# A change to a kernel

A Trainium2 kernel in raw Bass. Each change is traced through the code before it is run; then its result is given, and at the end why.

## The kernel

This version passes the check below. Parts that the changes do not touch are left out, as marked.

~~~python
from contextlib import ExitStack
import concourse.bass as bass
import numpy as np
from concourse import mybir
P = 128
class Steps:
    def __init__(self):
        self.value_of = {}
        self.counts = {}
        self.queues = {}
    def engine(self, name, own_sem):
        queue = []
        self.queues[name] = queue
        def do(emit, needs=(), mark=None, sem=None):
            at = own_sem if sem is None else sem
            by = 1 if sem is None else 16
# ... lines 17 to 23 left out
    def emit(self, name, engine):
        seen = {}
        for needs, emit, sem, by in self.queues[name]:
            for need in needs:
                at, value = self.value_of[need]
                if seen.get(at, 0) < value:
                    engine.wait_ge(at, value)
                    seen[at] = value
            ins = emit(engine)
            if sem is not None:
                ins.then_inc(sem, by)
def weight_columns(d, a, ed, sh1, sh2, e, h1, h2, out):
    k = d // P
    return {
        "wd": (P, (k, a)), "wt": (ed + 1, (a,)), "wf_node": (a, (a,)), "wf_time": (a, (a,)), "wu": (a + 1, (d,)),
        "w1": (P, (k, sh1)), "w2": (P, (k, sh2)), "w3": (P, (out,)), "we1": (P, (e, k, h1)), "we2": (P, (e, h2)),
        "we3": (P, (e // 2, out)), "b3": (e + 1, (out,)), "wg": (P, (k, e)), "bg": (1, (e,)),
        "b_d": (a, (1,)), "b_f": (a, (1,)), "b_1": (P, (k,)), "b_2": (P, (1,)), "b_e1": (P, (e,)), "b_e2": (P, (e // 2,)),
    }
def gnn_ffn(nc, x, src_t, attr_t, weights, dims, out):
    f32, bf16, i32 = mybir.dt.float32, mybir.dt.bfloat16, mybir.dt.int32
    ALU, ACT, AX = mybir.AluOpType, mybir.ActivationFunctionType, mybir.AxisListType
    N, D = x.shape
    ET = src_t.shape[1]
    D, A, ED, SH1, SH2, E_, H1, H2, OUT = dims
    NT = -(-N // P)
    TG = 5
    EG = ET // TG
    assert TG * NT <= 512 and ET % TG == 0
    LG = 3
    NL = -(-EG // LG)
# ... lines 55 to 64 stand in the diff
    TN = 4
    NG = -(-NT // TN)
    K = D // P
    assert (A, D, H1, H2, E_, SH1, SH2, OUT) == (64, 256, 128, 64, 4, 256, 128, 256)
# ... lines 69 to 75 stand in the diff
            return ctx.enter_context(nc.sbuf_tensor(name, shape, dt))
        def sem(name):
            return ctx.enter_context(nc.semaphore(name))
        s_pe, s_dve, s_act, s_pool = sem("s_pe"), sem("s_dve"), sem("s_act"), sem("s_pool")
        s_w, s_src, s_zero_tail, s_zero_ends = sem("s_w"), sem("s_src"), sem("s_zero_tail"), sem("s_zero_ends")
# ... lines 81 to 86 stand in the diff
        s_xln_in = [sem(f"s_xln_in{i}") for i in range(2)]
        s_out = [sem(f"s_out{i}") for i in range(2)]
        w_all = sb("w_all", list(weights.shape), f32)
        views, at = {}, 0
        for name, (used, shape) in weight_columns(*dims).items():
            free = int(np.prod(shape))
            v = w_all[0:used, at:at + free]
            at += free
            if len(shape) > 1:
# ... lines 96 to 98 left out
        wd, wf_node, wf_time = views["wd"], views["wf_node"], views["wf_time"]
# ... lines 100 to 105 left out
        b_d, b_f, b_1, b_2 = views["b_d"], views["b_f"], views["b_1"], views["b_2"]
        b_e1, b_e2 = views["b_e1"], views["b_e2"]
        iota_row = sb("iota_row", [P, P], f32)
        iota_col = sb("iota_col", [P, 1], f32)
        iota_bf = sb("iota_bf", [P, P], bf16)
        iota_wide = sb("iota_wide", [P, P, CL * R], bf16)
        ident = sb("ident", [P, P], f32)
        before = sb("before", [P, P], bf16)
        notbefore = sb("notbefore", [P, P], bf16)
        ones_bf = sb("ones_bf", [P, P], bf16)
        ones = sb("ones", [P, P], f32)
        eps_col = sb("eps_col", [P, 1], f32)
# ... lines 118 to 126 stand in the diff
            free = int(np.prod(shape))
            words = free if dt != bf16 else (free + 1) // 2
            a = arena[0:partitions, top[0]:top[0] + words]
            top[0] += words
            assert top[0] <= ARENA, top[0]
            if dt != f32:
                a = a.bitcast(dt)[:, 0:free]
            if len(shape) == 1:
                return a
            names = "abcd"[:len(shape)]
            return a.rearrange(f"p ({' '.join(names)}) -> p {' '.join(names)}",
                               **dict(zip(names[1:], shape[1:])))
        src_i = carve([ET], i32)
        hi = carve([ET], bf16)
        lo = carve([ET], bf16)
        thr = carve([NT], f32)
        ge_count = carve([NT + 1], f32)
        tot = carve([NT + 1], f32)
        n_i = carve([NT], i32)
        c_i = carve([NT], i32)
        n_chunks = carve([NT], f32)
        end_chunk = carve([NT], f32)
# ... lines 149 to 170 stand in the diff
        xn_a = carve([TN, D], f32)
# ... lines 172 to 193 stand in the diff
        x1 = [carve([TN, D], f32) for _ in range(2)]
        xn = carve([TN, D], f32)
        stat = carve([TN, 6], f32)
        mv = carve([TN, 2], f32)
        var_eps = carve([TN], f32)
        minus_half = carve([TN], f32)
        rs = carve([TN], f32)
        yt = carve([K, TN * P], f32)
        h1 = carve([K, TN * P], f32)
# ... lines 203 to 208 left out
        ge = carve([TN, E_], f32)
        sel1 = carve([TN, E_], f32)
        sel2 = carve([TN, E_], f32)
        sc = carve([TN, E_], f32)
        m1 = carve([TN], f32)
        m2 = carve([TN], f32)
        mt = carve([TN], f32)
        wa = carve([TN], f32)
        wb = carve([TN], f32)
        w5 = carve([TN, E_ + 1], f32)
# ... lines 219 to 224 stand in the diff
        pe = steps.engine("pe", s_pe)
        dve = steps.engine("dve", s_dve)
        act = steps.engine("act", s_act)
        pool = steps.engine("pool", s_pool)
        def b3d(a, n, m):
            return a.unsqueeze(2).to_broadcast([a.shape[0], n, m])
        def b3r(a, n, m):
            return a.unsqueeze(1).to_broadcast([a.shape[0], n, m])
        sp(lambda e: e.dma_start(src_i, src_t), mark="src", sem=s_src)
        sp(lambda e: e.dma_start(w_all[:], weights), mark="weights", sem=s_w)
        def load_attr(n):
            first, m = n * LG, min(LG, EG - n * LG)
            needs = [("feat", (n - NA) * LG + LG - 1)] if n >= NA else ["attr_ones"]
            sp(lambda e: e.dma_start(attr[n % NA][0:ED, 0:m * TG * P],
                                     attr_t[:, first * TG * P:(first + m) * TG * P]),
               needs, ("attr", n), s_attr[n % NA])
        dve(lambda e: e.memset(sums_all[:], 0.0), mark="zeros")
        for a in attr:
            dve(lambda e, a=a: e.memset(a[ED:ED + 1, :], 1.0), mark=("attr_ones_", id(a)))
        dve(lambda e: e.memset(ones_bf[:], 1.0), mark="attr_ones")
# ... lines 245 to 252 stand in the diff
                              allow_small_or_imprecise_dtypes=True))
        pool(lambda e: e.iota(iota_bf[:], pattern=[[1, P]], base=0, channel_multiplier=0,
                              allow_small_or_imprecise_dtypes=True))
        pool(lambda e: e.iota(iota_col[:], pattern=[[0, 1]], base=0, channel_multiplier=1,
# ... lines 257 to 332 stand in the diff
            return [("scattered", g - NP)] if g >= NP else []
        def bucket_onehot(g):
            dve(lambda e: e.tensor_tensor(onehot[g % 2], b3r(iota_bf[:, 0:NT], TG, NT), b3d(hi[:, g * TG:(g + 1) * TG], TG, NT), ALU.is_equal),
                [("counted", g - 2)] if g >= 2 else ["hi"], ("onehot", g))
        def features(g):
# ... lines 338 to 346 stand in the diff
                   (), ("places", g) if i == TG - 2 else None)
            dve(lambda e: e.tensor_tensor(picked, places3, hot_g, ALU.mult), [("places", g)] + ([("pos", g - 1)] if g else []), ("picked", g))
            def reduce_places(e):
                with nc.allow_low_precision(reason="one whole number below 2^24 and zeros: exact"):
                    return e.tensor_reduce(pos[g % NP], picked, AX.X, ALU.add)
            dve(reduce_places, [("picked", g)] + free(g), ("pos", g))
        def count_group(g):
            hot_g = onehot[g % 2]
            pe(lambda e: e.matmul(places, notbefore[:], hot_g.rearrange("p j b -> p (j b)"), start=False, stop=True, skip_group_check=True), [("picked", g)])
            for i in range(1, TG):
                pe(lambda e, i=i: e.matmul(places3[:, 0:i, :], ones_bf[:], b3r(hot_g[:, i, :], i, NT), start=False, stop=True, skip_group_check=True),
                   (), ("counted", g) if i == TG - 1 else None)
        def part_high(g):
            q = pay[g % NP]
            act(lambda e: e.activation(q[:, :, 0:A], feat_ps(g), ACT.Relu), [("feat", g)] + free(g), ("high", g))
            act(lambda e: e.activation(q[:, :, LO], lo[:, g * TG:(g + 1) * TG], ACT.Copy), ["lo"], ("lo", g))
            dve(lambda e: e.scalar_tensor_tensor(rest[g % 2], feat_ps(g), 0.0, q[:, :, 0:A], ALU.max, ALU.subtract),
                [("high", g)] + ([("low", g - 2)] if g >= 2 else []), ("rest", g))
        def part_mid(g):
            act(lambda e: e.activation(pay[g % NP][:, :, MID:MID + A], rest[g % 2], ACT.Copy), [("rest", g)], ("mid", g))
        def part_low(g):
            q = pay[g % NP]
            dve(lambda e: e.tensor_tensor(q[:, :, LOW:LOW + A], rest[g % 2], q[:, :, MID:MID + A], ALU.subtract),
# ... lines 370 to 380 stand in the diff
        BEHIND = max(lag for lag, _ in edge_stages)
        def node_first(a):
            n, w = nt[a], nt[a] * P
# ... lines 384 to 390 stand in the diff
                    sp(lambda e: e.dma_start(xg[0:rows[a][-1], full, :], xb[full * P:, :]), needs, ("x_part", a), s_x[a % 2])
                steps.value_of[("x", a)] = steps.value_of[("x_part" if full < n else "x_full", a)]
            def stats():
                for t in range(n):
                    dve(lambda e, t=t: e.bn_stats(stat_a[:, t, :], xg[:, t, :]), [("x", a)], ("stat_a", a, t))
                for t in range(n):
                    dve(lambda e, t=t: e.bn_aggr(mv_a[:, t, :], stat_a[:, t, :]), [("stat_a", a, t)] + ([("xn_a", a - 1)] if a else []), ("mv_a", a, t))
            def root():
                act(lambda e: e.activation(sd_a[:, 0:n], mv_a[:, 0:n, 1], ACT.Sqrt, bias=eps_col[:]), [("mv_a", a, n - 1)], ("sd_a", a))
            def normed():
                dve(lambda e: e.reciprocal(rs_a[:, 0:n], sd_a[:, 0:n]), [("sd_a", a)], ("rs_a", a))
                for t in range(n):
                    dve(lambda e, t=t: e.tensor_scalar(xn_a[:, t, :], xg[:, t, :], mv_a[:, t, 0:1], rs_a[:, t:t + 1], ALU.subtract, ALU.mult),
                        [("rs_a", a)] + ([("xt_ps", a - 1), ("xs_a", a - 1)] if a else []), ("xn_a", a) if t == n - 1 else None)
                dve(lambda e: e.tensor_tensor(xs_a[:, 0:n, :], xg[:, 0:n, :], xn_a[:, 0:n, :], ALU.add),
                    [("xn_a", a)] + ([("x_ln", a - 1)] if a else []), ("xs_a", a))
                sp(lambda e: e.dma_start(x_ln[a * P:(a + 1) * P, 0:n * D], xs_a[:, 0:n, :].rearrange("p t d -> p (t d)")),
                   [("xs_a", a)], ("x_ln", a), s_xln[a % 2])
            def transposes():
                for k in range(K):
                    for t in range(n):
                        pe(lambda e, k=k, t=t: e.transpose(bank[3 + k][:, t * P:(t + 1) * P], xn_a[:, t, k * P:(k + 1) * P], ident[:]),
                           [("xn_a", a)] + ([("xt_a", a - 1)] if a else []), ("xt_ps", a) if (k, t) == (K - 1, n - 1) else None)
            def evacuate():
                for k in range(K):
                    act(lambda e, k=k: e.activation(xt_a[:, k, 0:w], bank[3 + k][:, 0:w], ACT.Copy),
                        [("xt_ps", a)], ("xt_a", a) if k == K - 1 else None)
# ... lines 418 to 437 stand in the diff
                    stage(g - lag)
            if g % LG == 0 and g and g // LG + NA - 1 < NL:
# ... lines 440 to 488 stand in the diff
        dve(lambda e: e.memset(fused[A:A + 1, :], 1.0), mark="fused_one")
        def half(i, t):
            return bank[i[t // 2]][:, (t % 2) * D:(t % 2 + 1) * D]
        def prev(name, g, back=1):
# ... lines 493 to 499 stand in the diff
            dve(lambda e: e.tensor_scalar(cnt[:, 0:n], s3[:, :, A], 1.0, None, ALU.max), [summed], ("cnt", g))
            dve(lambda e: e.reciprocal(rcnt[:, 0:n], cnt[:, 0:n]), [("cnt", g)], ("rcnt", g))
            dve(lambda e: e.tensor_tensor(ntf[:, 0:n, :], s3[:, :, 0:A], b3d(rcnt[:, 0:n], n, A), ALU.mult),
                [("rcnt", g)] + prev("ntf_ps", g), ("ntf", g))
        def light_mean_t(g):
            n = nt[g]
            for t in range(n):
                pe(lambda e, t=t: e.transpose(bank[BS][0:A, t * P:(t + 1) * P], ntf[:, t, :], ident[:]),
                   [("ntf", g)] + prev("pre", g), ("ntf_ps", g) if t == n - 1 else None)
            act(lambda e: e.activation(ntf_t[:, 0:n * P], bank[BS][0:A, 0:n * P], ACT.Copy), [("ntf_ps", g)], ("ntf_t", g))
# ... lines 510 to 517 stand in the diff
            xq = x1[g % 2]
            for t in range(n):
                pe(lambda e, t=t: e.matmul(half(BX, t), fused[:, t * P:(t + 1) * P], wu, start=True, stop=True),
                   [("fused", g), "fused_one"] + prev("yt", g), ("up", g) if t == n - 1 else None)
            for t in range(0, n, 2):
                m = min(2, n - t)
                dve(lambda e, t=t, m=m: e.tensor_tensor(xq[:, t:t + m, :].rearrange("p t d -> p (t d)"), xs[g % 2][:, t:t + m, :].rearrange("p t d -> p (t d)"),
                                                        bank[BX[t // 2]][:, 0:m * D], ALU.add),
                    [("up", g), ("xs", g)] + prev("o", g, 2), ("x1", g) if t + 2 >= n else ("x1a", g))
            for t in range(n):
                dve(lambda e, t=t: e.bn_stats(stat[:, t, :], xq[:, t, :]), [("x1", g)], ("stat", g, t))
            for t in range(n):
                dve(lambda e, t=t: e.bn_aggr(mv[:, t, :], stat[:, t, :]), [("stat", g, t)] + prev("xn", g), ("mv", g, t))
            dve(lambda e: e.tensor_scalar(var_eps[:, 0:n], mv[:, 0:n, 1], EPS, None, ALU.add), [("mv", g, n - 1)], ("var_eps", g))
            pool(lambda e: e.tensor_tensor(rs[:, 0:n], var_eps[:, 0:n], minus_half[:, 0:n], ALU.pow), [("var_eps", g), "minus_half"] + prev("xn", g), ("rs", g))
            for t in range(n):
                dve(lambda e, t=t: e.tensor_scalar(xn[:, t, :], xq[:, t, :], mv[:, t, 0:1], rs[:, t:t + 1], ALU.subtract, ALU.mult),
                    [("rs", g)] + prev("y_ps", g), ("xn", g) if t == n - 1 else None)
        def light_y_t(g):
            n = nt[g]
            for k in range(K):
                for t in range(n):
                    pe(lambda e, k=k, t=t: e.transpose(bank[BX[k]][:, t * P:(t + 1) * P], xn[:, t, k * P:(k + 1) * P], ident[:]),
# ... lines 541 to 543 left out
        def light_gate(g):
            n = nt[g]
            gp = bank[BG][:, 0:n * E_]
            for t in range(n):
                at = gp[:, t * E_:(t + 1) * E_]
# ... lines 549 to 556 left out
        def light_top2(g):
            n = nt[g]
            last = [("ge", g)]
            at = [0]
# ... lines 561 to 640 left out
        def finish(g):
# ... lines 642 to 648 left out
            r0 = g * TN * P
# ... lines 650 to 674 left out
        def wait_outputs(e):
            for g in range(max(0, NG - 2), NG):
                at, value = steps.value_of[("stored", g)]
                e.wait_ge(at, value)
        with nc.Block() as block:
            @block.sync
            def _(e):
# ... lines 682 to 684 left out
            def _(e):
                steps.emit("pe", e)
            @block.vector
            def _(e):
                steps.emit("dve", e)
            @block.scalar
            def _(e):
                steps.emit("act", e)
            @block.gpsimd
            def _(e):
                steps.emit("pool", e)
def kernel(**inputs):
# ... lines 697 to 707 left out
    attr = np.zeros((ed, tiles * P), np.float32)
# ... lines 709 to 713 left out
    e, _, h1 = ew1.shape
    h2 = ew2.shape[2]
    parts = {
# ... lines 717 to 729 left out
    weights = np.zeros((P, sum(int(np.prod(shape)) for _, shape in columns.values())), np.float32)
    at = 0
# ... lines 732 to 738 left out
    for name, v in given:
        v = np.ascontiguousarray(v)
        arrays[f"in_{name}"] = v
        args.append(nc.dram_tensor(f"in_{name}", v.shape, mybir.dt.from_np(v.dtype), kind="ExternalInput").ap())
    args.append(nc.dram_tensor("out_rows", (n, d), mybir.dt.float32, kind="ExternalOutput").ap())
    gnn_ffn(nc, *args[:-1], dims, args[-1])
    return run_bass_kernel_spmd(nc, [arrays], core_ids=[0]).results[0]["out_rows"]
~~~

## The check

Each version is built for the chip and then run in the instruction-level simulator with its race detector on. The run must end, and the outputs must be finite and agree with the reference within bounds. A version can fail by a data race, a semaphore race, a deadlock, NaN or inf, wrong values, a read of memory that it has not written, or a refusal by the build. The simulator fills memory that was never written with NaN and refuses most reads of bytes that still belong to an earlier tile.

## Change 1, to the kernel above

~~~diff
--- before.py
+++ after.py
@@ -55,10 +55,18 @@
     R = 2
     CH = R * P
     SH = CH.bit_length() - 1
-    NCH = ET * P // CH + NT
     CL = 8
-    NCL = -(-NCH // CL)
-    NCH = NCL * CL
+    SHARES = (45, 35, 20)
+    cuts = [0]
+    for share in SHARES[:-1]:
+        cuts.append(cuts[-1] + max(LG, EG * share // 100 // LG * LG))
+    cuts.append(EG)
+    parts = [(cuts[k], cuts[k + 1]) for k in range(len(SHARES))]
+    part_of = [k for k, (g0, g1) in enumerate(parts) for _ in range(g0, g1)]
+    loads = [-(-((g1 - g0) * TG * P // CH + NT) // CL) for g0, g1 in parts]
+    n_ch = [n * CL for n in loads]
+    offs_at = [sum(n_ch[:k]) for k in range(len(parts))]
+    PT = max(g1 - g0 for g0, g1 in parts) * TG
     ONE, MID, LOW, LO, ROW = A, A + 1, 2 * A + 1, 3 * A + 1, 3 * A + 2
     SW = A + 1
     Z = 64
@@ -69,7 +77,8 @@
     EPS = 1e-5
     nt = [min(TN, NT - TN * g) for g in range(NG)]
     rows = [[min(P, N - (TN * g + t) * P) for t in range(nt[g])] for g in range(NG)]
-    table = nc.dram_tensor("table", (NCH * CH, ROW), bf16, kind="Internal").ap()
+    tables = [nc.dram_tensor(f"table{k}", (n * CH, ROW), bf16, kind="Internal").ap() for k, n in enumerate(n_ch)]
+    fused_dram = nc.dram_tensor("fused_node", (NG * A, TN * P), f32, kind="Internal").ap()
     x_ln = nc.dram_tensor("x_ln", (NG * P, TN * D), f32, kind="Internal").ap()
     with ExitStack() as ctx:
         def sb(name, shape, dt):
@@ -81,6 +90,8 @@
         NA, NP, NTB = 3, 6, 3
         s_attr = [sem(f"s_attr{i}") for i in range(NA)]
         s_scatter = [sem(f"s_scatter{i}") for i in range(NP)]
+        s_fused = [sem(f"s_fused{i}") for i in range(2)]
+        s_fused_in = [sem(f"s_fused_in{i}") for i in range(2)]
         s_table = [sem(f"s_table{i}") for i in range(NTB)]
         s_x = [sem(f"s_x{i}") for i in range(2)]
         s_xln = [sem(f"s_xln{i}") for i in range(2)]
@@ -118,9 +129,8 @@
         first_rank = sb("first_rank", [P, E_], f32)
         sums_all = sb("sums", [P, max(NT * SW, Z * ROW // 2)], f32)
         sums = sums_all[:, 0:NT * SW]
-        fused_node = sb("fused_node", [A, NG * TN * P], f32)
-        offs = sb("offs", [1, NCH], i32)
-        ARENA = 26500
+        offs = sb("offs", [1, sum(n_ch)], i32)
+        ARENA = 39000
         arena = sb("arena", [P, ARENA], f32)
         top = [0]
         def carve(shape, dt, partitions=P):
@@ -149,22 +159,26 @@
         first_chunk = carve([NT], f32)
         last_chunk = carve([NT], f32)
         zeros_row = carve([NT], f32)
-        base = carve([NT], f32)
+        base = [carve([NT], f32) for _ in parts]
         chunk_col = carve([2], f32)
         zero_idx = carve([CH // Z], i32)
-        iota_chunk = carve([NCH], f32)
-        started = carve([NCH], bf16)
+        iota_chunk = carve([max(n_ch)], f32)
+        started = carve([max(n_ch)], bf16)
         attr = [carve([LG * TG * P], f32, ED + 1) for _ in range(NA)]
         pay = [carve([TG, ROW], bf16) for _ in range(NP)]
         pos = [carve([TG], i32) for _ in range(NP)]
         onehot = [carve([TG, NT], bf16) for _ in range(2)]
         picked = carve([TG, NT], f32)
         rest = [carve([TG, A], f32) for _ in range(2)]
+        tab = [carve([CL, R, ROW], bf16) for _ in range(NTB)]
+        hot = [carve([P, CL * R], bf16) for _ in range(2)]
+        tab_lo = [carve([CL, R], bf16) for _ in range(2)]
+        sums_odd = carve([NT * SW], f32)
+        junk_v = [carve([PT], bf16) for _ in range(3)]
+        junk_a = [carve([PT], bf16) for _ in range(3)]
         shared_from = top[0]
         hi_i = carve([ET], i32)
         lo_i = carve([ET], i32)
-        junk_v = [carve([ET], bf16) for _ in range(3)]
-        junk_a = [carve([ET], bf16) for _ in range(3)]
         used_0 = top[0]
         top[0] = shared_from
         xa = [carve([TN, D], f32) for _ in range(2)]
@@ -172,22 +186,18 @@
         xs_a = carve([TN, D], f32)
         xt_a = carve([K, TN * P], f32)
         nf_a = carve([TN * P], f32, A)
+        fused_a = [carve([TN * P], f32, A) for _ in range(2)]
         stat_a = carve([TN, 6], f32)
         mv_a = carve([TN, 2], f32)
         sd_a = carve([TN], f32)
         rs_a = carve([TN], f32)
         used_1 = max(top[0], used_0)
         top[0] = 0
-        tab = [carve([CL, R, ROW], bf16) for _ in range(NTB)]
-        hot = [carve([P, CL * R], bf16) for _ in range(2)]
-        tab_lo = [carve([CL, R], bf16) for _ in range(2)]
-        sums_odd = carve([NT * SW], f32)
-        used_2 = top[0]
-        top[0] = 0
         cnt = carve([TN], f32)
         rcnt = carve([TN], f32)
         ntf = carve([TN, A], f32)
         ntf_t = carve([TN * P], f32, A)
+        fused_in = [carve([TN * P], f32, A) for _ in range(2)]
         pre = carve([TN * P], f32, A)
         fused = carve([TN * P], f32, A + 1)
         xs = [carve([TN, D], f32) for _ in range(2)]
@@ -219,6 +229,7 @@
         w_wide = carve([TN, E_ // 2, 2 * H2], f32)
         w5_t = carve([TN * P], f32, E_ + 1)
         o = [carve([TN, D], f32) for _ in range(2)]
+        assert max(used_1, top[0]) <= ARENA, (used_1, top[0])
         bank = [ctx.enter_context(nc.psum_tensor(f"bank{i}", [P, 512], f32)) for i in range(8)]
         steps = Steps()
         sp = steps.engine("sp", None)
@@ -245,8 +256,8 @@
         dve(lambda e: e.memset(ones[:], 1.0))
         dve(lambda e: e.memset(eps_col[:], EPS))
         dve(lambda e: e.memset(zeros_row, 0.0))
-        dve(lambda e: e.memset(ge_count[:, 0:1], float(ET)))
         dve(lambda e: e.memset(ge_count[:, NT:NT + 1], 0.0))
+        dve(lambda e: e.memset(sums_odd, 0.0))
         for q in pay:
             dve(lambda e, q=q: e.memset(q[:, :, ONE:ONE + 1], 1.0))
         pool(lambda e: e.iota(iota_row[:], pattern=[[1, P]], base=0, channel_multiplier=0,
@@ -257,76 +268,89 @@
                               allow_small_or_imprecise_dtypes=True))
         pool(lambda e: e.iota(first_rank[:], pattern=[[-1, E_]], base=E_, channel_multiplier=0,
                               allow_small_or_imprecise_dtypes=True))
-        pool(lambda e: e.iota(iota_chunk, pattern=[[1, NCH]], base=0, channel_multiplier=0,
+        pool(lambda e: e.iota(iota_chunk, pattern=[[1, max(n_ch)]], base=0, channel_multiplier=0,
                               allow_small_or_imprecise_dtypes=True), mark="iota")
         dve(lambda e: e.tensor_scalar(thr, iota_row[:, 0:NT], -1.0, 0.5, ALU.mult, ALU.add), ["iota"], "thr")
         dve(lambda e: e.tensor_copy(iota_wide[:], b3d(iota_bf[:], P, CL * R)))
         dve(lambda e: e.tensor_scalar(before[:], iota_row[:], iota_col[:, 0:1], None, ALU.is_gt))
         dve(lambda e: e.tensor_scalar(notbefore[:], iota_row[:], iota_col[:, 0:1], None, ALU.is_le))
         dve(lambda e: e.tensor_scalar(ident[:], iota_row[:], iota_col[:, 0:1], None, ALU.is_equal), mark="const")
-        tail = ET * P
         zsrc = sums_all[:].bitcast(bf16)
-        for n, r0 in enumerate(range(tail, NCH * CH, P * Z)):
-            m = min(P * Z, NCH * CH - r0)
-            q, left = m // Z, m % Z
-            for c0, cn, w in ((r0, q, Z), (r0 + q * Z, 1, left)):
-                if cn and w:
-                    sp(lambda e, c0=c0, cn=cn, w=w: e.dma_start(
-                        table[c0:c0 + cn * w, :].rearrange("(p r) c -> p (r c)", r=w), zsrc[0:cn, 0:w * ROW]),
-                       ["zeros"], ("tail", c0), s_zero_tail)
-                    steps.value_of["tail"] = steps.value_of[("tail", c0)]
+        for k, (g0, g1) in enumerate(parts):
+            for r0 in range((g1 - g0) * TG * P, n_ch[k] * CH, P * Z):
+                m = min(P * Z, n_ch[k] * CH - r0)
+                q, left = m // Z, m % Z
+                for c0, cn, w in ((r0, q, Z), (r0 + q * Z, 1, left)):
+                    if cn and w:
+                        sp(lambda e, k=k, c0=c0, cn=cn, w=w: e.dma_start(
+                            tables[k][c0:c0 + cn * w, :].rearrange("(p r) c -> p (r c)", r=w), zsrc[0:cn, 0:w * ROW]),
+                           ["zeros"], ("tail", k, c0), s_zero_tail)
+                        steps.value_of["tail"] = steps.value_of[("tail", k, c0)]
         for n in range(min(NA, NL)):
             load_attr(n)
         dve(lambda e: e.tensor_scalar(hi_i, src_i, 7, None, ALU.arith_shift_right), ["src"], "hi_i")
         dve(lambda e: e.tensor_copy(hi, hi_i), ["hi_i"], "hi")
-        split = 1 + (NT - 1) * 55 // 100
-        for c in range(1, split):
-            act(lambda e, c=c: e.activation(junk_a[c % 3], hi, ACT.Sign, bias=thr[:, c:c + 1], accum_out=ge_count[:, c:c + 1]),
-                ["hi", "thr"] + ([("sign", c - 3)] if c > 3 else []), ("sign", c))
-        for c in range(split, NT):
-            dve(lambda e, c=c: e.tensor_scalar(junk_v[c % 3], hi, float(c), None, ALU.is_ge, ALU.add, accum_out=ge_count[:, c:c + 1]),
-                ["hi"] + ([("ge", c - 3)] if c >= split + 3 else []), ("ge", c))
         dve(lambda e: e.tensor_scalar(lo_i, src_i, 127, None, ALU.bitwise_and), (), "lo_i")
         dve(lambda e: e.tensor_copy(lo, lo_i), ["lo_i"], "lo")
-        dve(lambda e: e.tensor_scalar(ge_count[:, 1:split], ge_count[:, 1:split], float(ET), 0.5, ALU.add, ALU.mult),
-            [("sign", split - 1)], "ge_count")
-        pe(lambda e: e.matmul(bank[1][:, 0:NT + 1], ones[:], ge_count, start=True, stop=True), ["ge_count", ("ge", NT - 1), "const"], "tot_ps")
-        dve(lambda e: e.tensor_copy(tot, bank[1][:, 0:NT + 1]), ["tot_ps"], "tot")
-        dve(lambda e: e.tensor_tensor(n_i, tot[:, 0:NT], tot[:, 1:NT + 1], ALU.subtract), ["tot"], "n_i")
-        dve(lambda e: e.tensor_scalar(c_i, n_i, SH, None, ALU.arith_shift_right), ["n_i"], "c_i")
-        dve(lambda e: e.tensor_scalar(n_chunks, c_i, 1.0, None, ALU.add), ["c_i"], "n_chunks")
-        dve(lambda e: e.tensor_tensor_scan(end_chunk, n_chunks, zeros_row, 0.0, ALU.add, ALU.add), ["n_chunks"], "end_chunk")
-        dve(lambda e: e.tensor_tensor(first_chunk, end_chunk, n_chunks, ALU.subtract), ["end_chunk"], "first_chunk")
-        dve(lambda e: e.tensor_scalar(last_chunk, end_chunk, -1.0, None, ALU.add), (), "last_chunk")
-        dve(lambda e: e.tensor_scalar(base, first_chunk, float(CH), None, ALU.mult), ["first_chunk"], "base")
-        pe(lambda e: e.matmul(bank[1][0:NT, 128:129], first_chunk[0:1, :], ones[0:1, 0:1], start=True, stop=True),
-           ["first_chunk", "tot"])
-        pe(lambda e: e.matmul(bank[1][0:NT, 129:130], last_chunk[0:1, :], ones[0:1, 0:1], start=True, stop=True),
-           ["last_chunk"], "chunk_ps")
-        dve(lambda e: e.tensor_copy(chunk_col[0:NT, :], bank[1][0:NT, 128:130]), ["chunk_ps"], "chunk_col")
-        for r in range(CH // Z):
-            dve(lambda e, r=r: e.tensor_scalar(zero_idx[0:NT, r:r + 1], chunk_col[0:NT, 1:2], float(CH // Z), float(r), ALU.mult, ALU.add),
-                ["chunk_col"], ("zero_idx", r))
-        zrows = table.rearrange("(n r) c -> n (r c)", r=Z)
-        for r in range(CH // Z):
-            pool(lambda e, r=r: e.indirect_dma_start(
-                out=zrows, out_offset=bass.IndirectOffsetOnAxis(ap=zero_idx[0:NT, r:r + 1], axis=0),
-                in_=zsrc[0:NT, 0:Z * ROW], in_offset=None, bounds_check=NCH * CH // Z - 1, oob_is_err=False),
-                 [("zero_idx", r), "tail"], ("ends", r), s_zero_ends)
-        ends = ("ends", CH // Z - 1)
-        dve(lambda e: e.tensor_scalar(started[0:NT, :], iota_chunk[0:NT, :], chunk_col[0:NT, 0:1], None, ALU.is_ge),
-            ["chunk_col"], "started")
-        for n, c0 in enumerate(range(0, NCH, 512)):
-            w = min(512, NCH - c0)
-            pe(lambda e, c0=c0, w=w, n=n: e.matmul(bank[2 + n % 2][0:1, 0:w], ones_bf[0:NT, 0:1], started[0:NT, c0:c0 + w], start=True, stop=True),
-               ["started"] + ([("offs", n - 2)] if n >= 2 else []), ("offs_ps", n))
-            dve(lambda e, c0=c0, w=w, n=n: e.tensor_scalar(offs[0:1, c0:c0 + w], bank[2 + n % 2][0:1, 0:w], -1.0, float(SW), ALU.add, ALU.mult),
-                [("offs_ps", n)], ("offs", n))
-        last_offs = ("offs", (NCH - 1) // 512)
+        def tiles_of(k):
+            return hi[:, parts[k][0] * TG:parts[k][1] * TG], (parts[k][1] - parts[k][0]) * TG
+        def sign_count(k, c):
+            h, n = tiles_of(k)
+            act(lambda e: e.activation(junk_a[c % 3][:, 0:n], h, ACT.Sign, bias=thr[:, c:c + 1], accum_out=ge_count[:, c:c + 1]),
+                ["hi", "thr"] + ([("sign", k, c - 3)] if c > 3 else []) + ([("tot_ps", k - 1)] if k else []), ("sign", k, c))
+        def compare_count(k, c, first):
+            h, n = tiles_of(k)
+            dve(lambda e: e.tensor_scalar(junk_v[c % 3][:, 0:n], h, float(c), None, ALU.is_ge, ALU.add, accum_out=ge_count[:, c:c + 1]),
+                ["hi"] + ([("ge", k, c - 3)] if c >= first + 3 else []), ("ge", k, c))
+        def sizes(k, split):
+            n = tiles_of(k)[1]
+            ps = bank[6]
+            dve(lambda e: e.memset(ge_count[:, 0:1], float(n)), [("tot_ps", k - 1)] if k else [], ("ge_all", k))
+            dve(lambda e: e.tensor_scalar(ge_count[:, 1:split], ge_count[:, 1:split], float(n), 0.5, ALU.add, ALU.mult),
+                [("sign", k, split - 1)], ("ge_count", k))
+            pe(lambda e: e.matmul(ps[:, 0:NT + 1], ones[:], ge_count, start=True, stop=True),
+               [("ge_count", k), "const"] + last_read[6] + ([("ge", k, NT - 1)] if split < NT else []), ("tot_ps", k))
+            dve(lambda e: e.tensor_copy(tot, ps[:, 0:NT + 1]), [("tot_ps", k)], ("tot", k))
+            dve(lambda e: e.tensor_tensor(n_i, tot[:, 0:NT], tot[:, 1:NT + 1], ALU.subtract), [("tot", k)], ("n_i", k))
+            dve(lambda e: e.tensor_scalar(c_i, n_i, SH, None, ALU.arith_shift_right), [("n_i", k)], ("c_i", k))
+            dve(lambda e: e.tensor_scalar(n_chunks, c_i, 1.0, None, ALU.add), [("c_i", k)], ("n_chunks", k))
+            dve(lambda e: e.tensor_tensor_scan(end_chunk, n_chunks, zeros_row, 0.0, ALU.add, ALU.add), [("n_chunks", k)], ("end_chunk", k))
+            dve(lambda e: e.tensor_tensor(first_chunk, end_chunk, n_chunks, ALU.subtract), [("end_chunk", k)], ("first_chunk", k))
+            dve(lambda e: e.tensor_scalar(last_chunk, end_chunk, -1.0, None, ALU.add), (), ("last_chunk", k))
+            dve(lambda e: e.tensor_scalar(base[k], first_chunk, float(CH), None, ALU.mult), [("first_chunk", k)], ("base", k))
+            pe(lambda e: e.matmul(ps[0:NT, 128:129], first_chunk[0:1, :], ones[0:1, 0:1], start=True, stop=True), [("first_chunk", k), ("tot", k)])
+            pe(lambda e: e.matmul(ps[0:NT, 129:130], last_chunk[0:1, :], ones[0:1, 0:1], start=True, stop=True), [("last_chunk", k)], ("chunk_ps", k))
+            dve(lambda e: e.tensor_copy(chunk_col[0:NT, :], ps[0:NT, 128:130]), [("chunk_ps", k)], ("chunk_col", k))
+            last_read[6] = [("chunk_col", k)]
+            for r in range(CH // Z):
+                dve(lambda e, r=r: e.tensor_scalar(zero_idx[0:NT, r:r + 1], chunk_col[0:NT, 1:2], float(CH // Z), float(r), ALU.mult, ALU.add),
+                    [("chunk_col", k)] + ([("ends", k - 1)] if k else []), ("zero_idx", k, r))
+            zrows = tables[k].rearrange("(n r) c -> n (r c)", r=Z)
+            for r in range(CH // Z):
+                pool(lambda e, r=r: e.indirect_dma_start(
+                    out=zrows, out_offset=bass.IndirectOffsetOnAxis(ap=zero_idx[0:NT, r:r + 1], axis=0),
+                    in_=zsrc[0:NT, 0:Z * ROW], in_offset=None, bounds_check=n_ch[k] * CH // Z - 1, oob_is_err=False),
+                     [("zero_idx", k, r), "tail"], ("ends", k) if r == CH // Z - 1 else ("end", k, r), s_zero_ends)
+            dve(lambda e: e.tensor_scalar(started[0:NT, 0:n_ch[k]], iota_chunk[0:NT, 0:n_ch[k]], chunk_col[0:NT, 0:1], None, ALU.is_ge),
+                [("chunk_col", k)], ("started", k))
+            for i, c0 in enumerate(range(0, n_ch[k], 512)):
+                w = min(512, n_ch[k] - c0)
+                b = bank[7 - i % 2][0:1, 0:w]
+                pe(lambda e, c0=c0, w=w, b=b: e.matmul(b, ones_bf[0:NT, 0:1], started[0:NT, c0:c0 + w], start=True, stop=True),
+                   [("started", k)] + last_read[7 - i % 2], ("offs_ps", k, i))
+                dve(lambda e, k=k, c0=c0, w=w, b=b: e.tensor_scalar(offs[0:1, offs_at[k] + c0:offs_at[k] + c0 + w], b, -1.0, float(SW), ALU.add, ALU.mult),
+                    [("offs_ps", k, i)], ("offs", k, i))
+                last_read[7 - i % 2] = [("offs", k, i)]
+            steps.value_of[("sized", k)] = steps.value_of[("offs", k, (n_ch[k] - 1) // 512)]
+        last_read = {6: [], 7: []}
+        split = 1 + (NT - 1) * 50 // 100
+        for c in range(1, split):
+            sign_count(0, c)
+        for c in range(split, NT):
+            compare_count(0, c, split)
+        sizes(0, split)
         places = bank[0][:, 0:TG * NT]
         places3 = places.rearrange("p (j b) -> p j b", j=TG)
-        pe(lambda e: e.matmul(places, ones[0:1, :], b3r(base[0:1, :], TG, NT), start=True, stop=True, skip_group_check=True),
-           ["base"])
         def feat_ps(g):
             return bank[1 + g % 2][:, 0:TG * A].rearrange("p (j a) -> p j a", j=TG)
         def free(g):
@@ -338,9 +362,13 @@
             for j in range(TG):
                 t = (g % LG) * TG + j
                 pe(lambda e, j=j, t=t: e.matmul(feat_ps(g)[:, j, :], attr[g // LG % NA][:, t * P:(t + 1) * P], wt, start=True, stop=True),
-                   [("attr", g // LG), "weights", last_offs] + ([("rest", g - 2)] if g >= 2 else []), ("feat", g) if j == TG - 1 else None)
+                   [("attr", g // LG), "weights", ("sized", 0)] + ([("rest", g - 2)] if g >= 2 else []), ("feat", g) if j == TG - 1 else None)
         def find_places(g):
             hot_g = onehot[g % 2]
+            k = part_of[g]
+            if g == parts[k][0]:
+                pe(lambda e: e.matmul(places, ones[0:1, :], b3r(base[k][0:1, :], TG, NT), start=True, stop=True, skip_group_check=True),
+                   [("base", k)] + ([("picked", g - 1)] if g else []), ("placed", k))
             pe(lambda e: e.matmul(places, before[:], hot_g.rearrange("p j b -> p (j b)"), start=False, stop=True, skip_group_check=True), [("onehot", g), "const"])
             for i in range(TG - 1):
                 pe(lambda e, i=i: e.matmul(places3[:, i + 1:TG, :], ones_bf[:], b3r(hot_g[:, i, :], TG - 1 - i, NT), start=False, stop=True, skip_group_check=True),
@@ -370,11 +398,12 @@
                 [("mid", g)], ("low", g))
         def scatter(g):
             q = g % NP
+            k = part_of[g]
             for j in range(TG):
                 pool(lambda e, j=j: e.indirect_dma_start(
-                    out=table, out_offset=bass.IndirectOffsetOnAxis(ap=pos[q][:, j:j + 1], axis=0),
-                    in_=pay[q][:, j, :], in_offset=None, bounds_check=NCH * CH - 1, oob_is_err=False),
-                     [("low", g), ("pos", g), ("lo", g), ends],
+                    out=tables[k], out_offset=bass.IndirectOffsetOnAxis(ap=pos[q][:, j:j + 1], axis=0),
+                    in_=pay[q][:, j, :], in_offset=None, bounds_check=n_ch[k] * CH - 1, oob_is_err=False),
+                     [("low", g), ("pos", g), ("lo", g), ("ends", k)],
                      ("scattered", g) if j == TG - 1 else ("scattering", g, j), s_scatter[q])
         edge_stages = [(2, count_group), (0, bucket_onehot), (1, find_places), (0, features), (3, part_low), (1, part_high),
                        (2, part_mid), (3, scatter)]
@@ -384,7 +413,7 @@
             xg, xb = xa[a % 2], x[a * TN * P:min((a + 1) * TN * P, N), :]
             def load():
                 full = sum(r == P for r in rows[a])
-                needs = [("xn_a", a - 2), ("xs_a", a - 2)] if a >= 2 else ["lo", ("sign", split - 1), ("ge", NT - 1)]
+                needs = [("xn_a", a - 2), ("xs_a", a - 2)] if a >= 2 else ["lo"]
                 if full:
                     sp(lambda e: e.dma_start(xg[:, 0:full, :], xb[0:full * P, :].rearrange("(t p) d -> p t d", p=P)), needs, ("x_full", a), s_x[a % 2])
                 if full < n:
@@ -418,20 +447,99 @@
             def down():
                 for k in range(K):
                     pe(lambda e, k=k: e.matmul(bank[5][0:A, 0:w], wd[:, k, :], xt_a[:, k, 0:w], start=k == 0, stop=k == K - 1),
-                       [("xt_a", a)], ("down", a) if k == K - 1 else None)
+                       [("xt_a", a)] + ([("fused_a", a - 1)] if a else []), ("down", a) if k == K - 1 else None)
             def down_relu():
                 act(lambda e: e.activation(nf_a[:, 0:w], bank[5][0:A, 0:w], ACT.Relu, bias=b_d), [("down", a)], ("nf_a", a))
             def fuse():
-                pe(lambda e: e.matmul(bank[6][0:A, 0:w], wf_node, nf_a[:, 0:w], start=True, stop=True), [("nf_a", a)], ("fuse", a))
+                pe(lambda e: e.matmul(bank[5][0:A, 0:w], wf_node, nf_a[:, 0:w], start=True, stop=True), [("nf_a", a)], ("fuse", a))
             def keep():
-                act(lambda e: e.activation(fused_node[:, a * TN * P:a * TN * P + w], bank[6][0:A, 0:w], ACT.Identity, bias=b_f),
-                    [("fuse", a)], ("fused_node", a))
-            return [load, lambda: None, stats, root, normed, transposes, evacuate, down, down_relu, fuse, keep]
+                act(lambda e: e.activation(fused_a[a % 2][:, 0:w], bank[5][0:A, 0:w], ACT.Identity, bias=b_f),
+                    [("fuse", a)] + ([("fused_kept", a - 2)] if a >= 2 else []), ("fused_a", a))
+            def store():
+                sp(lambda e: e.dma_start(fused_dram[a * A:(a + 1) * A, 0:w], fused_a[a % 2][:, 0:w]), [("fused_a", a)], ("fused_kept", a), s_fused[a % 2])
+            return [load, lambda: None, stats, root, normed, transposes, evacuate, down, down_relu, fuse, keep, store]
         period = max(EG // (NG + 1), 1)
         at_group = {}
         for a in range(NG):
             for k, step in enumerate(node_first(a)):
                 at_group.setdefault(a * max(period, 11) + k, []).append(step)
+        room = max(1, parts[0][1] - 2 * NP - 4)
+        per = -(-(NT - 1) * (len(parts) - 1) // room)
+        at = NP
+        for k in range(1, len(parts)):
+            for c in range(1, NT, per):
+                at_group.setdefault(at, []).append(lambda k=k, c=c: [sign_count(k, x_) for x_ in range(c, min(c + per, NT))])
+                at += 1
+            at_group.setdefault(at, []).append(lambda k=k: sizes(k, NT))
+        all_zeroed = [("ends", len(parts) - 1)]
+        regs = []
+        hots = [0]
+        def sum_steps(k):
+            t0 = sum(loads[:k])
+            banks = [6, 7] if k < len(parts) - 1 else [3, 4, 5, 6, 7]
+            done = [("scattered", g) for g in range(max(0, parts[k][1] - NP), parts[k][1])]
+            def load(n):
+                t = t0 + n
+                sp(lambda e: e.dma_start(tab[t % NTB], tables[k][n * CL * CH:(n + 1) * CL * CH, :].rearrange("(c p r) w -> p c r w", p=P, r=R)),
+                   ([("sum_ps", t - NTB)] if t >= NTB else []) + (done if n == 0 else []), ("tab", t), s_table[t % NTB])
+            def make_hot(n):
+                t = t0 + n
+                two = t % 2
+                dve(lambda e: e.tensor_copy(tab_lo[two], tab[t % NTB][:, :, :, LO]), [("tab", t)] + ([("hot", t - 2)] if t >= 2 else []), ("tab_lo", t))
+                dve(lambda e: e.tensor_tensor(hot[two], iota_wide[:], b3r(tab_lo[two].rearrange("p c r -> p (c r)"), P, CL * R), ALU.is_equal),
+                    [("tab_lo", t)] + ([("sum_ps", t - 2)] if t >= 2 else []), ("hot", t))
+            def ps_of(n, c):
+                h = 2 * n + c // 4
+                return bank[banks[h % len(banks)]][:, (c % 4) * SW:(c % 4 + 1) * SW], banks[h % len(banks)]
+            def add_up(n):
+                t = t0 + n
+                for c in range(CL):
+                    ps, b = ps_of(n, c)
+                    needs = [("hot", t)] + (last_read[b] if c % 4 == 0 else [])
+                    for i, (r, c0, w) in enumerate([(r, c0, w) for r in range(R) for c0, w in ((0, SW), (MID, A), (LOW, A))]):
+                        pe(lambda e, c=c, ps=ps, i=i, r=r, c0=c0, w=w: e.matmul(ps[:, 0:w], hot[t % 2][:, :, c * R + r], tab[t % NTB][:, c, r, c0:c0 + w],
+                                                                                start=i == 0, stop=i == 3 * R - 1),
+                           needs, (("sum_ps", t) if c == CL - 1 else ("sum_ps4", t)) if (c % 4, i) == (3, 3 * R - 1) else None)
+                    if c % 4 == 3:
+                        last_read[b] = [("added", t, c)]
+            def add_in(n):
+                t = t0 + n
+                at_of = [None] * CL
+                for c in range(CL):
+                    def emit(e, c=c):
+                        if not regs:
+                            regs.extend(e.alloc_register(f"column{i}") for i in range(CL))
+                        if c == 0:
+                            e.reg_load(regs, offs[0:1, t * CL:(t + 1) * CL])
+                            at_of[:] = [e.snap(r, min_val=0, max_val=(NT - 1) * SW) for r in regs]
+                        d = (sums, sums_odd)[c % 2][:, bass.ds(at_of[c], SW)]
+                        return e.tensor_tensor(d, d, ps_of(n, c)[0], ALU.add)
+                    before_it = [("added", t, c - 2)] if c >= 2 else ([("added", t - 1, CL - 2 + c)] if t else [])
+                    dve(emit, [("sum_ps4", t) if c < 4 else ("sum_ps", t), ("sized", k)] + all_zeroed + before_it, ("added", t, c))
+            return load, make_hot, add_up, add_in
+        def sum_turns(k):
+            load, make_hot, add_up, add_in = sum_steps(k)
+            n_loads = loads[k]
+            def turn(n):
+                if n == 0:
+                    for m in range(min(NTB - 1, n_loads)):
+                        load(m)
+                if n < n_loads:
+                    if n + NTB - 1 < n_loads:
+                        load(n + NTB - 1)
+                    make_hot(n)
+                if n >= 1:
+                    add_in(n - 1)
+                if n < n_loads:
+                    add_up(n)
+            return [lambda n=n: turn(n) for n in range(n_loads + 1)]
+        for k in range(len(parts) - 1):
+            g0, g1 = parts[k + 1]
+            start = g0 + BEHIND + NP + 2
+            turns = sum_turns(k)
+            stop = g1 + BEHIND
+            for i, turn in enumerate(turns):
+                at_group.setdefault(start + i * (stop - start) // len(turns), []).append(turn)
         for g in range(max(EG + BEHIND, max(at_group) + 1)):
             for lag, stage in edge_stages:
                 if 0 <= g - lag < EG:
@@ -440,49 +548,14 @@
                 load_attr(g // LG + NA - 1)
             for step in at_group.get(g, []):
                 step()
-        scatter_done = [("scattered", g) for g in range(max(0, EG - NP), EG)]
-        first_half_done = [("fused_node", NG - 1)] + [("x_ln", a) for a in range(max(0, NG - 2), NG)]
-        def load_table(n):
-            needs = [("sum_ps", n - NTB)] if n >= NTB else scatter_done + first_half_done + [("low", EG - 1), ("counted", EG - 1), ("feat", EG - 1)]
-            sp(lambda e: e.dma_start(tab[n % NTB], table[n * CL * CH:(n + 1) * CL * CH, :].rearrange("(c p r) w -> p c r w", p=P, r=R)),
-               needs, ("tab", n), s_table[n % NTB])
-        def make_hot(n):
-            two = n % 2
-            dve(lambda e: e.tensor_copy(tab_lo[two], tab[n % NTB][:, :, :, LO]), [("tab", n)] + ([("hot", n - 2)] if n >= 2 else []), ("tab_lo", n))
-            dve(lambda e: e.tensor_tensor(hot[two], iota_wide[:], b3r(tab_lo[two].rearrange("p c r -> p (c r)"), P, CL * R), ALU.is_equal),
-                [("tab_lo", n)] + ([("sum_ps", n - 2)] if n >= 2 else []), ("hot", n))
-        def add_up(n):
-            for c in range(CL):
-                ps = bank[4 * (n % 2) + c // 4][:, (c % 4) * SW:(c % 4 + 1) * SW]
-                for i, (r, c0, w) in enumerate([(r, c0, w) for r in range(R) for c0, w in ((0, SW), (MID, A), (LOW, A))]):
-                    pe(lambda e, c=c, ps=ps, i=i, r=r, c0=c0, w=w: e.matmul(ps[:, 0:w], hot[n % 2][:, :, c * R + r], tab[n % NTB][:, c, r, c0:c0 + w],
-                                                                            start=i == 0, stop=i == 3 * R - 1),
-                       [("hot", n)] + ([("added", n - 2, CL - 1)] if n >= 2 else []), ("sum_ps", n) if (c, i) == (CL - 1, 3 * R - 1) else None)
-        regs = []
-        def add_in(n):
-            at_of = [None] * CL
-            for c in range(CL):
-                def emit(e, c=c):
-                    if not regs:
-                        regs.extend(e.alloc_register(f"column{i}") for i in range(CL))
-                    if c == 0:
-                        e.reg_load(regs, offs[0:1, n * CL:(n + 1) * CL])
-                        at_of[:] = [e.snap(r, min_val=0, max_val=(NT - 1) * SW) for r in regs]
-                    d = (sums, sums_odd)[c % 2][:, bass.ds(at_of[c], SW)]
-                    return e.tensor_tensor(d, d, bank[4 * (n % 2) + c // 4][:, (c % 4) * SW:(c % 4 + 1) * SW], ALU.add)
-                before_it = ("added", n, c - 2) if c >= 2 else (("added", n - 1, CL - 2 + c) if n else "odd_zeros")
-                dve(emit, [("sum_ps", n), before_it], ("added", n, c))
-        for n in range(NCL):
-            load_table(n)
-            make_hot(n)
-            if n == 0:
-                dve(lambda e: e.memset(sums_odd, 0.0), mark="odd_zeros")
-            add_up(n)
-            if n:
-                add_in(n - 1)
-        add_in(NCL - 1)
-        dve(lambda e: e.tensor_tensor(sums, sums, sums_odd, ALU.add), [("added", NCL - 1, CL - 1), ("added", NCL - 1, CL - 2)], "summed")
+        for b in (3, 4, 5):
+            last_read[b] = [("fused_a", NG - 1), ("xt_a", NG - 1)]
+        for turn in sum_turns(len(parts) - 1):
+            turn()
+        last = sum(loads) - 1
+        dve(lambda e: e.tensor_tensor(sums, sums, sums_odd, ALU.add), [("added", last, CL - 1), ("added", last, CL - 2)], "summed")
         summed = "summed"
+        first_half_done = [(name, a) for a in range(max(0, NG - 2), NG) for name in ("x_ln", "fused_kept")]
         BX, BO, BH, BS, BG = (0, 1), (2, 3), (4, 5), 6, 7
         dve(lambda e: e.memset(minus_half, -0.5), [summed], "minus_half")
         dve(lambda e: e.memset(w5[:, :, E_:E_ + 1], 1.0))
@@ -493,7 +566,9 @@
             return [(name, g - back)] if g >= back else []
         def load_xs(g):
             sp(lambda e: e.dma_start(xs[g % 2][:, 0:nt[g], :].rearrange("p t d -> p (t d)"), x_ln[g * P:(g + 1) * P, 0:nt[g] * D]),
-               [summed] + prev("x1", g, 2), ("xs", g), s_xln_in[g % 2])
+               [summed] + first_half_done + prev("x1", g, 2), ("xs", g), s_xln_in[g % 2])
+            sp(lambda e: e.dma_start(fused_in[g % 2][:, 0:nt[g] * P], fused_dram[g * A:(g + 1) * A, 0:nt[g] * P]),
+               prev("pre", g, 2), ("fused_in", g), s_fused_in[g % 2])
         def light_mean(g):
             n = nt[g]
             s3 = sums[:, g * TN * SW:(g * TN + n) * SW].rearrange("p (t c) -> p t c", c=SW)
@@ -510,8 +585,8 @@
         def light_fuse(g):
             w = nt[g] * P
             pe(lambda e: e.matmul(bank[BS][0:A, 0:w], wf_time, ntf_t[:, 0:w], start=True, stop=True), [("ntf_t", g)], ("fuse_ps", g))
-            dve(lambda e: e.tensor_tensor(pre[:, 0:w], bank[BS][0:A, 0:w], fused_node[:, g * TN * P:g * TN * P + w], ALU.add),
-                [("fuse_ps", g)] + prev("fused", g), ("pre", g))
+            dve(lambda e: e.tensor_tensor(pre[:, 0:w], bank[BS][0:A, 0:w], fused_in[g % 2][:, 0:w], ALU.add),
+                [("fuse_ps", g), ("fused_in", g)] + prev("fused", g), ("pre", g))
             act(lambda e: e.activation(fused[0:A, 0:w], pre[:, 0:w], ACT.Relu), [("pre", g)], ("fused", g))
         def light_up(g):
             n = nt[g]
~~~

### Trace

1. The hunks, in order.
- H1 replaces one chunk count `NCH` by three parts (`parts`, `part_of`, `loads`, `n_ch`, `offs_at`, `PT`).
- H2-H3 use three DRAM `tables`, add DRAM `fused_dram` and add semaphores `s_fused` and `s_fused_in`.
- H4-H6 drop `fused_node` and set `ARENA` to 39000. `tab`, `hot`, `tab_lo`, `sums_odd` and `junk_*` now sit before `shared_from`; `fused_a` and `fused_in` are added.
- H7-H8 move the `ge_count` and `sums_odd` memsets, zero the tails per table, and add `sign_count`, `compare_count` and `sizes` on banks 6 and 7.
- H9-H10 reload the bases in `find_places` and scatter per part.
- H11-H12 move `fuse` to bank 5, add `store`, and interleave counting and summing turns with the edge groups.
- H13-H15 run the last part's sum on banks 3-7, and the second half reads `fused_in`.

2. Sizes. `N` and `ET` are not printed, so a trial shape is used: NT=79, ET=1250, EG=250. `cuts` become 0, 111, 198, 250. `loads` are (277+79)/8 -> 45, (217+79)/8 -> 37 and (130+79)/8 -> 27. `t0*CL` equals `offs_at[k]`, because `n_ch = loads*CL`. Bucket chunks sum to at most edges//CH + NT, so they fit `n_ch[k]`. Each bucket has more chunk rows than edges, so unused rows lie at or above the tail start. Every row read is scattered, zeroed by `ends`, or zeroed by `tail`.

3. Arena. Before `shared_from` there are about 2500+1896+540+9340 words, plus tab 4656, hot 2048, tab_lo 16, sums_odd 5135 and junk 1665, or 27796. The shared part adds about 6700, giving 34500 < 39000. The whole kernel comes to about 203.6 kB per partition: arena 156000, sums 24832, weights about 12600, the rest about 10200. The Trainium skill gives about 208 KiB usable (212992), so it fits at this shape.

4. Do repeated `sizes` calls overwrite live data? `sign_count(1, c)` waits `("tot_ps", 0)`, the PE read of `ge_count`; the column 0 memset waits the same. `first_chunk` and `last_chunk` were read by PE before `chunk_ps(k-1)`, which DVE waited on. `started` was read before `offs_ps(k-1)`, also waited on by DVE. `zero_idx` waits `("ends", k-1)`, so the old indirect DMAs are finished. `base` is one tile per part. Junk slots at c<=3 of a new part follow `tot_ps(k-1)`, which follows the last sign. Closed.

5. Can `s_zero_ends` be met by the wrong increments? `ends(0)` is 64, `ends(1)` is 128, `ends(2)` is 192. Part 1's zero DMAs need `zero_idx(1)`, which waits for 64. Part 2's need `zero_idx(2)`, which waits for 128. No two parts' increments are in flight together, so each threshold belongs to its own DMAs. `zsrc` is the memory of `sums`; `add_in` carries `all_zeroed`, that is `ends(2)`, so no sum changes the zero source early.

6. Bases at a part's start. At step g0+1 the order is `count_group(g0-1)`, then `find_places(g0)`. The new `start=True` matmul waits `("picked", g0-1)`, DVE's last read of bank 0. It clears the bits and overwrites the old running counts with `base[k]`; PE matmuls run in order. Later groups accumulate with `start=False`. Positions are thus relative to `tables[k]`, and `scatter` picks the same `part_of[g]`. `count_group(g0-1)` lands before the overwrite and is correctly discarded.

7. Is any need emitted later than its user? With room=95, per=2 there are 39 counting slots per part, so `sizes(1)` is at group 45 and `sizes(2)` at 84. Part 1's `find_places` comes at 112, and part 0's sum starts at 111+3+6+2=122. Its turns spread over (201-122)=79 groups for 46 turns. Part 1's sum runs from 209 to 253 with 38 turns, in rising order. A very small EG would make `stop - start` negative and reverse the turns; that needs part 1 or the last part under 8 groups, which a graph with this arena and TG does not suggest. The shape is unprinted, so this stays a small risk. Inside a turn `add_in(n-1)` precedes `add_up(n)`, and `load(n+2)` needs `sum_ps` of t-1. Needs point backwards, so no cycle forms.

8. PSUM banks 6 and 7 during sums. `h=2n+c//4` gives bank 6 then 7. PE's first write of bank 6 in load t waits `("added", t-1, 3)`, and bank 7 waits `("added", t-1, 7)`. DVE reads c<4 after `sum_ps4`, while PE writes only the other bank. `start=True` for a new column clears bits of finished columns but not their data. In the last part five banks rotate; 3, 4 and 5 start from `fused_a(NG-1)` and `xt_a(NG-1)`, the last ACT reads. `sizes` uses the same `last_read` chain. No bank is touched by two engines unordered.

9. Bank 5 now holds both `down` and `fuse`. `fuse(a)` waits `nf_a(a)`, the ACT read of `down`; `down(a+1)` waits `fused_a(a)`. There are twelve node steps against a minimum spacing of 11, so `store(a)` and `load(a+1)` may share a group; `store` is listed first and `fused_a` precedes it. `fused_a[a%2]` is rewritten after `fused_kept(a-2)`, which also keeps each `s_fused` to one DMA in flight.

10. Partial table reads. Part 0's first load waits the last six `scattered` marks, one per slot semaphore. The next scatter on a slot follows `free(g+NP)`, which waits on the earlier one, so the counts are not mixed. `load(t)` waits `sum_ps(t-3)`, protecting `tab` and `s_table`. Running sums chain through `added(t, c-2)` or `added(t-1, 6/7)`, across parts too. `reg_load` follows `("sized", k)`.

11. Second half overlay. The removed `load_table` needs included `x_ln`, `counted` and `feat`. PE order places `counted` before the last sums, and scatters cover `feat` and `low`. However, DVE's `minus_half`, `w5` and `fused` memsets wait only `summed`, not the last `x_ln` and `fused_kept` DMAs. Do they overwrite `xs_a` or `fused_a`? The old second-half carve passed the 26500 assert; with `fused_in` (1024) it ends by 27524. `xs_a` starts at `shared_from`+3072, about 30868, and `fused_a` is higher. There is no overlap at the trial shape.

12. `fused_in` is loaded behind the SP waits for `summed` and `first_half_done` of `load_xs(g)`; both parities of `fused_kept` are included. Only columns 0:w are written and read. `pre(g)` waits `fused_in(g)`, and reuse waits `pre(g-2)`. The early `xa` load waits only `lo`, which suffices because junk left the shared space.

13. Weighing: no certain fault is found. The riskiest new access is the sum into `sums` while it is still the zero source, closed by `+ all_zeroed + before_it`; next is the overlay of step 11, closed by offsets. Remaining doubt is the unprinted shape, for space and turn spacing. The forecast is a pass.

Verdict before the run: it passes the check (chance of passing: 82 in 100).

### Result

The version passed the check.

## Why change 1 passed

A near version produced NaN or inf:

~~~text
NonfiniteError: sums has 1854 nan elements, 0.1523708710288239%
~~~

From that version to this one (the hunks that bear on the fault; 4 others are left out):

~~~diff
--- before.py
+++ after.py
@@ -464,11 +464,13 @@
             for k, step in enumerate(node_first(a)):
                 at_group.setdefault(a * max(period, 11) + k, []).append(step)
+        room = max(1, parts[0][1] - 2 * NP - 4)
+        per = -(-(NT - 1) * (len(parts) - 1) // room)
+        at = NP
         for k in range(1, len(parts)):
-            g0, g1 = parts[k - 1]
-            room = max(1, g1 - g0 - 2 * NP - 4)
-            per = -(-(NT - 1) // room)
-            for i, c in enumerate(range(1, NT, per)):
-                at_group.setdefault(g0 + NP + i, []).append(lambda k=k, c=c, per=per: [sign_count(k, x_) for x_ in range(c, min(c + per, NT))])
-            at_group.setdefault(max(g1 - NP, g0 + NP + (NT - 2) // per + 1), []).append(lambda k=k: sizes(k, NT))
+            for c in range(1, NT, per):
+                at_group.setdefault(at, []).append(lambda k=k, c=c: [sign_count(k, x_) for x_ in range(c, min(c + per, NT))])
+                at += 1
+            at_group.setdefault(at, []).append(lambda k=k: sizes(k, NT))
+        all_zeroed = [("ends", len(parts) - 1)]
         regs = []
         hots = [0]
@@ -514,5 +516,5 @@
                         return e.tensor_tensor(d, d, ps_of(n, c)[0], ALU.add)
                     before_it = [("added", t, c - 2)] if c >= 2 else ([("added", t - 1, CL - 2 + c)] if t else [])
-                    dve(emit, [("sum_ps4", t) if c < 4 else ("sum_ps", t), ("sized", k)] + before_it, ("added", t, c))
+                    dve(emit, [("sum_ps4", t) if c < 4 else ("sum_ps", t), ("sized", k)] + all_zeroed + before_it, ("added", t, c))
             return load, make_hot, add_up, add_in
         def sum_turns(k):
~~~

`zsrc` is `sums_all` seen as bf16, so the indirect DMAs in `sizes` write zeros only while `sums` is still zero. Summing now overlaps scattering, and the easiest break is an `add_in` ahead of the last `sizes`.

In the near version `sizes(2)` was queued near the end of part 1, at `max(g1 - NP, ...)`, group 192 at the trial shape, while part 0's turns start at group 122 and its first add comes with the second turn, at 123. Its DMAs then read partial fp32 sums as the padding for `tables[2]`. A 16-bit half of an fp32 number can be a bf16 NaN. The message bears this out: 1854 elements at 0.15237 percent make 1216768 in all, which is 98 times 12416, the shape of the bf16 view `zsrc[0:NT, 0:Z * ROW]` with NT = 98. The NaN were thus counted in the zero source as these DMAs read it.

The passing version queues the counting of parts 1 and 2 from `at = NP` on, which puts `sizes(2)` at group 84 at the trial shape, and adds `all_zeroed = [("ends", len(parts) - 1)]` to every add. The wait alone on the old schedule would block DVE before it reached `zero_idx` of part 2, a deadlock by the code's queue order (not run). `ends(2)` covers the earlier parts, since each part's `zero_idx` waits `("ends", k - 1)`.

The deciding rule comes from the code: a buffer lent as a zero source must not be written before its last reader finishes. The NaN message supports it.

On a chip. No chip run of this version is shown, and a pass in the simulator leaves that open.

The trace in hindsight. The forecast was right. Step 5 decided it, with step 7's placing of `sizes(2)` at group 84, which recounts correctly. Step 3 has false figures: "weights about 12600" is 14684 bytes (3671 words), "junk 1665" is 1668, and "27796" is 27729. The total becomes about 205.7 kB, still below 212992. Step 11's "about 30868" is then 30801, still above 27524. Step 1 counts fifteen hunks where sixteen are printed: the seventh is only the arena assert, so its labels from H7 on are one too low. No other false step was found. The shape NT=79, ET=1250 was a guess (the ratio in the near version's message points to NT=98), and steps 2, 3, 7 and 11 rest on it; step 11 also leans on left-out carves through the old assert. The pass settles that the build found space and that the turn order worked at the real shape, in the simulator only.

To carry over. When a change starts accumulation before all setup is finished, find every DMA that still reads the accumulator as a zero source. Check both that the first add waits for the last of them and that this wait is queued after the work it depends on.
